# A change to a kernel

A Trainium2 kernel in raw Bass. Each change is traced through the code before it is run; then its result is given, and at the end why.

## The inputs

From the reference program:

~~~python
kernel_name = 'mk_lm_tower_d2_tok_ids512_r4_a0b03f'
~~~

The reference program's inputs, by name, type and shape:

~~~text
x: int32 [4, 512]
itok_BS_0_4999: int32 [4, 512]
fside_BS_numeric_value: float32 [4, 512]
mask_BS_i1_0: int32 [4, 512]
L0_tok_event_table: float32 [5000, 128]
L0_tok_value_table: float32 [1250, 128]
L0_tok_w1: float32 [1, 64]
L0_tok_b1: float32 [64]
L0_tok_w2: float32 [64, 128]
L0_tok_b2: float32 [128]
L0_attn_Wq: float32 [128, 128]
L0_attn_bq: float32 [128]
L0_attn_Wk: float32 [128, 128]
L0_attn_bk: float32 [128]
L0_attn_Wv: float32 [128, 128]
L0_attn_bv: float32 [128]
L0_attn_Wo: float32 [128, 128]
L0_attn_bo: float32 [128]
L0_ffn_Wq: float32 [128, 1024]
L0_ffn_bq: float32 [1024]
L0_ffn_keys: float32 [8, 2, 64, 64]
L0_ffn_w_down: float32 [4096, 128]
L0_ffn_w_up: float32 [4096, 128]
L1_attn_w_q: float32 [128, 512]
L1_attn_w_k: float32 [128, 512]
L1_attn_w_v: float32 [128, 512]
L1_attn_w_out: float32 [512, 128]
L1_attn_b_out: float32 [128]
L1_ffn_gate_weight: float32 [128, 16]
L1_ffn_w1: float32 [16, 128, 128]
L1_ffn_b1: float32 [16, 128]
L1_ffn_w2: float32 [16, 128, 128]
L1_ffn_b2: float32 [16, 128]
~~~

## The kernel

This version passes the check below. Parts that the changes do not touch are left out, as marked.

~~~python
import concourse.bass as bass
from concourse import mybir
from contextlib import ExitStack
def tower(nc, x_idx, val_idx, num_rows, mask_idx, event_table, value_table, tok_w1, tok_b1, tok_w2b2,
          a0_wqkv, a0_bqkv, a0_wo, a0_bo, pk_wqT, pk_bq, pk_keys, pk_down, pk_up,
          a1_wq, a1_wk, a1_wv, a1_wo, a1_bo, moe_gate, moe_w1, moe_b1, moe_w2, moe_b2, out):
    F32, BF16, F32R = mybir.dt.float32, mybir.dt.bfloat16, mybir.dt.float32r
    I32, U32 = mybir.dt.int32, mybir.dt.uint32
    ALU, ACT, AX = mybir.AluOpType, mybir.ActivationFunctionType, mybir.AxisListType
    ds = bass.ds
    P = 128
    B, S, D = 4, 512, 128
    TPB = S // P
    NT = B * TPB
    EPS = 1e-5
    HD = tok_w1.shape[0]
    H = 8
    UNITS = H * TPB
    DH0 = D // H
    AUG = 32
    HPG = P // AUG
    DH1 = 64
    NK, TOP = 64, 8
    HK = H * TOP
    NU, NV = 128, 32
    HALF = P // 2
    GT = 16
    GP = HALF // GT
    IG = 4
    NE, CAP = 16, S // 16 * 2
    EP = 32
    EMB = (0, 4, 5, 6)
    GATED = 9
    with ExitStack() as ctx:
        def sb(name, shape, dt=F32):
            return ctx.enter_context(nc.sbuf_tensor(name, shape, dt))
        def sem(name):
            return ctx.enter_context(nc.semaphore(name))
        bank = [ctx.enter_context(nc.psum_tensor(f"bank{i}", [P, 512], F32))[:, :] for i in range(2)]
        quad = ctx.enter_context(nc.psum_tensor("quad", [P, 4, 512], F32))
        bank += [quad[:, i, :] for i in range(4)]
        bank += [ctx.enter_context(nc.psum_tensor(f"bank{i}", [P, 512], F32))[:, :] for i in (6, 7)]
        h = sb("h", [P, NT * D])
        ident = sb("ident", [P, P])
        ones = sb("ones", [P, P])
        mhalf = sb("mhalf", [P, TPB * H])
        phalf = sb("phalf", [P, TPB * H])
        def h_tile(t):
            return h[:, ds(t * D, D)]
# ... lines 50 to 54 left out
        xnT = sb("xnT", [P, S])
# ... lines 56 to 69 left out
        class Scope:
            def __init__(self):
                self.stack = ExitStack()
            def sb(self, name, shape, dt=F32):
                return self.stack.enter_context(nc.sbuf_tensor(name, shape, dt))
            def close(self):
                self.stack.close()
        class AttentionMemory:
            def __init__(self, n, sc, k_parts):
                self.qT = sc.sb(n + "_qT", [P, H, S], F32R)
                self.kT = sc.sb(n + "_kT", [P, k_parts, H, S], F32R)
                self.v = sc.sb(n + "_v", [P, TPB, H, P], F32R)
                self.eT = sc.sb(n + "_eT", [P, 2, 2, TPB, S], F32R)
                self.e = sc.sb(n + "_e", [P, 3, S])
                self.en = sc.sb(n + "_en", [P, 3, S])
                self.negmax = sc.sb(n + "_negmax", [P, 4])
                self.rowsum = sc.sb(n + "_rowsum", [P, 4])
                self.rrec = sc.sb(n + "_rrec", [P, 4])
# ... lines 88 to 110 left out
        sC = Scope()
        relu_in = sC.sb("relu_in", [P, NV, P])
        vals_t = sC.sb("vals", [P, NV * P])
        vals = vals_t[:].rearrange("p (v t) -> p v t", v=NV)
        one_u_t = sC.sb("one_u", [P, NU, HALF], BF16)
        iota_u_t = sC.sb("iota_u", [P, NU, HALF], BF16)
        one_u, iota_u = one_u_t[:], iota_u_t[:]
        one_v = sC.sb("one_v", [P, NV, HALF], BF16)
        w_v = sC.sb("w_v", [P, 3, NV, HALF], BF16)
        iota8 = sC.sb("iota8", [P, 1, TOP])
        wqT_s = vals_t[:, 0:1024].rearrange("p (h d) -> p h d", h=H)
        keys_s = vals_t[:, 1024:2048].rearrange("p (h n) -> p h n", h=H)
        bqb_s = vals_t[:, 2048:3072].rearrange("p (h t) -> p h t", h=H)
        keyw = sC.sb("keyw", [P, H * P])
        keyb = sC.sb("keyb", [P, H * P])
        sc = sC.sb("sc", [P, H, 2, NK])
        m8 = sC.sb("m8", [P, H, 2, TOP])
        i8 = sC.sb("i8", [P, H, 2, TOP], U32)
        i8f = sC.sb("i8f", [P, H, TOP])
        g_sb = sC.sb("g_sb", [P, 2, GT * NV])
# ... lines 131 to 142 left out
        pT = sC.sb("pT", [P, HALF])
        pres = sC.sb("pres", [P, 2, HALF])
        psp = sC.sb("psp", [P, 3, HALF], BF16)
# ... lines 146 to 172 left out
        consts, v_zero = sem("consts_ready"), sem("v0_cleared")
# ... lines 174 to 179 left out
            def __init__(self, n):
                self.var = sem(n + "_var_ready")
                self.rstd = sem(n + "_rstd_ready")
                self.xn = sem(n + "_xn_ready")
                self.ps = sem(n + "_xnT_in_psum")
                self.sb = sem(n + "_xnT_in_sbuf")
# ... lines 186 to 207 left out
        augT_ps, augT_act, augT_dve = sem("augT_in_psum"), sem("augT_by_act"), sem("augT_by_dve")
        p1_ps, p1_hi, p1_lo = sem("proj1_in_psum"), sem("proj1_hi"), sem("proj1_lo")
        bq_b, kw_ps, kw_sb = sem("bq_spread"), sem("keyw_in_psum"), sem("keyw_in_sbuf")
        sc_ps, sc_raw, sc_sb, best, pexp, uvp_rdy = sem("scores_in_psum"), sem("scores_copied"), sem("scores_ready"), sem("best_ready"), sem("pexp"), sem("uvp_ready")
        uvpT_ps, uvpT_sb, onehot = sem("uvpT_in_psum"), sem("uvpT_in_sbuf"), sem("onehot_ready")
        g_cp, vals_pool = sem("g_copied"), sem("vals_by_pool")
        i8f_rdy = sem("second_index_as_float")
        place_rdy, ext_rdy, psp_rdy, third_w = sem("second_place_one_hot"), sem("second_index_picked"), sem("weight_parts_ready"), sem("third_weight_part")
        g_ps, vals_rdy, in_ps, relu_rdy = sem("g_in_psum"), sem("vals_ready"), sem("inner_in_psum"), sem("relu_ready")
        ffn_ps, ffn_add = sem("ffn_in_psum"), sem("ffn_added")
        lg_ps, lg_sb, lg_exp_in, lg_exp, aff_rdy = sem("gate_in_psum"), sem("gate_max"), sem("gate_exp_in"), sem("gate_exp"), sem("aff_ready")
# ... lines 219 to 224 left out
        def _(sp):
# ... lines 226 to 243 left out
            sp.dma_start(wu_t[:], pk_up).then_inc(ld_exp, 16)
            sp.wait_ge(a0.add, B)
            sp.dma_start(vals_t[:, 0:1024], pk_wqT).then_inc(ld_pk, 16)
            sp.dma_start(vals_t[:, 1024:2048], pk_keys).then_inc(ld_pk, 16)
# ... lines 248 to 261 left out
        def _(pool):
# ... lines 263 to 267 left out
            nc.gpsimd.affine_select(out=ident[:], in_=ident[:], compare_op=ALU.not_equal, fill=1.0, base=0,
                                    pattern=[[-1, P]], channel_multiplier=1).then_inc(consts, 1)
            def gather(b):
                for t in range(b * TPB, (b + 1) * TPB):
                    for rows, idx, table in ((ev_rows, idx_e, event_table), (vv_rows, idx_v, value_table)):
                        nc.gpsimd.indirect_dma_start(
                            out=rows[:, t * D:(t + 1) * D], out_offset=None, in_=table,
                            in_offset=bass.IndirectOffsetOnAxis(ap=idx[:, t:t + 1].bitcast(U32), axis=0)).then_inc(gath[b], 16)
            pool.wait_ge(ld_idx, 32)
            gather(0)
            gather(1)
            def rstd_step(ln, i, n):
                pool.wait_ge(ln.var, i + 1)
                nc.gpsimd.tensor_tensor(rstd[:, 0:n], veps[:, 0:n], mhalf[:, 0:n], ALU.pow).then_inc(ln.rstd, 1)
            def normalise(a, b):
                m = a.mem
                for s in range(UNITS):
                    pool.wait_ge(a.rc, b * UNITS + s + 1)
                    if s >= 3:
                        pool.wait_ge(a.tr, b * UNITS + s - 2)
                    nc.gpsimd.tensor_tensor(m.en[:, s % 3, :], m.e[:, s % 3, :],
                                            m.rrec[:, s % 4:s % 4 + 1].to_broadcast([P, S]),
                                            ALU.mult).then_inc(a.nr, 1)
            def powers0(b):
                rstd_step(lnB, b, TPB)
                if isinstance(b, int) and b == 0:
                    gather(2)
                    gather(3)
                pool.wait_ge(sig2, b + 1)
                nc.gpsimd.tensor_tensor(st0[:, 2], st0[:, 1], phalf[:].rearrange("p (j h) -> p j h", j=TPB),
                                        ALU.pow).then_inc(sigma, 1)
# ... lines 299 to 302 left out
            normalise(a0, B - 1)
            pool.wait_ge(a0.add, B)
            nc.gpsimd.iota(iota_u, [[1, NU], [0, HALF]], base=0, channel_multiplier=0,
                           allow_small_or_imprecise_dtypes=True).then_inc(consts, 1)
            nc.gpsimd.iota(iota8[:], [[0, 1], [1, TOP]], base=0, channel_multiplier=0,
                           allow_small_or_imprecise_dtypes=True).then_inc(consts, 1)
            def scores_bias(t):
                for q in range(2):
                    pool.wait_ge(sc_raw, t * 2 + q + 1)
                    part = sc[:, 4 * q:4 * q + 4].rearrange("p h a n -> p (h a n)")
                    nc.gpsimd.tensor_tensor(part, part, keyb[:, q * 512:(q + 1) * 512], ALU.add).then_inc(sc_sb, 1)
            def pick_second(t):
                pool.wait_ge(i8f_rdy, t + 1)
                pool.wait_ge(place_rdy, t + 1)
                nc.gpsimd.tensor_tensor(ext[:, 1].rearrange("p (h k) a -> p h k a", h=H),
                                        ext[:, 1].rearrange("p (h k) a -> p h k a", h=H),
                                        i8f[:].unsqueeze(2).to_broadcast([P, H, TOP, TOP]),
                                        ALU.mult).then_inc(ext_rdy, 1)
            def third_part(t):
                pool.wait_ge(psp_rdy, t + 1)
                for n in range(2):
                    tok = slice(n * HALF // 2, (n + 1) * HALF // 2)
                    nc.gpsimd.tensor_tensor(w_v[:, 2, :, tok], one_v[:, :, tok],
                                            psp[:, 2, tok].unsqueeze(1).to_broadcast([P, NV, HALF // 2]),
                                            ALU.mult).then_inc(third_w, 1)
            def weigh_second(t):
                for c in range(GP):
                    pool.wait_ge(g_cp, t * GP + c + 1)
                    span = slice(HALF + c * GT, HALF + (c + 1) * GT)
                    nc.gpsimd.tensor_tensor(vals[:, :, span], relu_in[:, :, span],
                                            g_sb[:, c % 2, :].rearrange("p (t v) -> p v t", v=NV),
                                            ALU.mult).then_inc(vals_pool, 1)
            rstd_step(lnC, 0, 1)
            scores_bias(0)
            pick_second(0)
            rstd_step(lnC, 1, 1)
            third_part(0)
            scores_bias(1)
            with pool.Fori(0, NT - 2) as t:
                weigh_second(t)
                pick_second(t + 1)
                rstd_step(lnC, t + 2, 1)
                third_part(t + 1)
                scores_bias(t + 2)
            weigh_second(NT - 2)
            pick_second(NT - 1)
            third_part(NT - 1)
            weigh_second(NT - 1)
            rstd_step(lnD, 0, TPB)
            with pool.Fori(0, B - 1) as b:
# ... lines 353 to 358 left out
        def _(act):
            def copy_xnT(ln, i, n=S, src=None, dst=None):
                act.wait_ge(ln.ps, i + 1)
                nc.scalar.copy(xnT[:, 0:n] if dst is None else dst,
                               bank[7][:, 0:n]).then_inc(ln.sb, 1)
            def attention(a, b, next_ln=None):
                m = a.mem
                def exp(s):
                    act.wait_ge(a.mx, b * UNITS + s + 1)
                    if s >= 3:
                        act.wait_ge(a.nr, b * UNITS + s - 2)
                    nc.scalar.activation(m.e[:, s % 3, :], bank[s % 2][:, :], ACT.Exp,
                                         bias=m.negmax[:, s % 4:s % 4 + 1],
                                         accum_out=m.rowsum[:, s % 4:s % 4 + 1]).then_inc(a.ex, 1)
                def expT_hi(s):
                    hd, j = s // TPB, s % TPB
                    act.wait_ge(a.tr, b * UNITS + s + 1)
                    if j == 0 and hd >= 2:
                        act.wait_ge(a.pv, b * UNITS + TPB * (hd - 1))
                    nc.scalar.copy(m.eT[:, hd % 2, 0, :, j * P:(j + 1) * P],
                                   bank[2 + s % 2].rearrange("p (c n) -> p c n", c=TPB)).then_inc(a.hi, 1)
                def outT(g):
                    act.wait_ge(a.pv, b * UNITS + TPB * a.group * (g + 1))
                    nc.scalar.copy(a.oT[:, g, :], bank[4 + g % 2]).then_inc(a.ots, 1)
                for s in range(UNITS + 9):
                    if s < UNITS:
                        exp(s)
                    if 0 <= s - 3 < UNITS:
                        expT_hi(s - 3)
                    done = s - 8
                    if done > 0 and done % (TPB * a.group) == 0:
                        outT(done // (TPB * a.group) - 1)
                    if s == UNITS + 4 and next_ln is not None:
                        copy_xnT(next_ln, b + 1)
# ... lines 393 to 396 left out
            def heads0(b):
                act.wait_ge(qkv_sb, b * TPB + TPB)
                nc.scalar.square(k2, k4).then_inc(squares, 1)
                nc.scalar.copy(ka[:, :, :, 0:DH0], k4)
                act.wait_ge(dev_rdy, b + 1)
                nc.scalar.square(dev2, dev).then_inc(squares, 1)
                nc.scalar.square(q2, q4).then_inc(squares, 1)
                act.drain()
                act.wait_ge(k_aug_rdy, b + 1)
                nc.scalar.copy(k_st[:, :, :, 0, :].bitcast(F32R), k_aug[:].unsqueeze(2).to_broadcast([P, TPB * H, 2, AUG])).then_inc(st_hi, 1)
                act.wait_ge(v_zero, 1)
                for a in range(HPG):
                    last = nc.scalar.copy(mB.v[:, :, a:H:HPG, a * AUG:a * AUG + DH0],
                                          qkv0[:, :, 2 * D:].rearrange("p j (g a d) -> p j g a d", a=HPG, d=DH0)[:, :, :, a, :])
                last.then_inc(v0_hi, 1)
                for n in range(H):
                    act.wait_ge(augT_ps, b * 2 * H + n + 1)
                    nc.scalar.copy(mB.kT[:, 0, n, :], bank[n % 4][:, :]).then_inc(augT_act, 1)
                    if n == 3:
                        act.wait_ge(nf, b + 1)
                        nc.scalar.activation(st0[:, 6], st0[:, 5], ACT.Exp, scale=-1.0).then_inc(enf, 1)
                act.wait_ge(aug, b + 1)
                nc.scalar.copy(q_st[:, :, 0:2, :].bitcast(F32R), q_aug[:].unsqueeze(2).to_broadcast([P, TPB * H, 2, AUG])).then_inc(st_hi, 1)
                for n in range(0, H, 2):
                    act.wait_ge(augT_ps, b * 2 * H + H + n + 1)
                    nc.scalar.copy(mB.qT[:, n, :], bank[n % 4][:, :]).then_inc(augT_act, 1)
            copy_xnT(lnB, 0)
            heads0(0)
            with act.Fori(0, B - 1) as b:
                attention(a0, b, lnB)
                heads0(b + 1)
            attention(a0, B - 1)
            for n, (dst, src) in enumerate(((keyw, 0), (keyw, 1), (keyb, 2), (keyb, 3))):
                act.wait_ge(kw_ps, n + 1)
                nc.scalar.copy(dst[:, (src % 2) * 512:(src % 2) * 512 + 512], bank[src][:, :]).then_inc(kw_sb, 1)
            def relu_inner(t):
                if not (isinstance(t, int) and t == 0):
                    act.wait_ge(vals_rdy, t * GP)
                    act.wait_ge(vals_pool, t * GP)
                for g in range(NV // IG):
                    act.wait_ge(in_ps, t * (NV // IG) + g + 1)
                    nc.scalar.activation(relu_in[:, IG * g:IG * g + IG, :],
                                         bank[g % 2][:, :].rearrange("p (v t) -> p v t", v=IG),
                                         ACT.Relu).then_inc(relu_rdy, 1)
            def softmax_exp(t):
                act.wait_ge(best, t + 1)
                nc.scalar.activation(pe_[:], pe_[:], ACT.Exp).then_inc(pexp, 1)
            def copy_xnT_tile(t):
                if not (isinstance(t, int) and t == 0):
                    act.wait_ge(in_ps, t * (NV // IG))
                copy_xnT(lnC, t, P)
            def copy_uvpT(t):
                act.wait_ge(uvpT_ps, t + 1)
                for dst, c in ((uT, 1), (vT, 2), (pT, 3)):
                    for q in range(2):
                        last = nc.scalar.copy(dst[q * HALF:(q + 1) * HALF, :],
                                              bank[7][q * HALF:(q + 1) * HALF,
                                                      c * P + q * HALF:c * P + (q + 1) * HALF])
                last.then_inc(uvpT_sb, 1)
            def copy_scores(t):
                if not (isinstance(t, int) and t == 0):
                    act.wait_ge(best, t)
                for q in range(2):
                    act.wait_ge(sc_ps, t * 2 + q + 1)
                    nc.scalar.copy(sc[:, 4 * q:4 * q + 4].rearrange("p h a n -> p (h a n)"),
                                   bank[q][:, :]).then_inc(sc_raw, 1)
            def second_index(t):
                act.wait_ge(best, t + 1)
                if not (isinstance(t, int) and t == 0):
                    act.wait_ge(ext_rdy, t)
                nc.scalar.copy(i8f[:], i8[:, :, 1, :]).then_inc(i8f_rdy, 1)
            def copy_weights(t):
                for c in range(GP):
                    act.wait_ge(g_ps, t * GP + c + 1)
                    if c >= 2:
                        act.wait_ge(vals_pool, t * GP + c - 1)
                    nc.scalar.copy(g_sb[:, c % 2, :], quad[:, 2 * (c % 2) + 1, :]).then_inc(g_cp, 1)
            copy_xnT_tile(0)
            copy_scores(0)
            relu_inner(0)
# ... lines 477 to 495 left out
            def heads1(b):
                for n in range(2 * H + TPB):
                    act.wait_ge(p1_ps, b * (2 * H + TPB) + n + 1)
                    src = bank[n % 4][:, :]
                    if n < H:
                        nc.scalar.mul(mD.qT[:, n, :], src, a1.scale).then_inc(p1_hi, 1)
                    elif n < 2 * H:
                        nc.scalar.copy(mD.kT[:, 0, n - H, :], src).then_inc(p1_hi, 1)
                    else:
                        nc.scalar.copy(mD.v[:, n - 2 * H, :, 0:DH1],
                                       src.rearrange("p (h d) -> p h d", h=H)).then_inc(p1_hi, 1)
            copy_xnT(lnD, 0)
            heads1(0)
# ... lines 509 to 512 left out
            for b in range(B):
                act.wait_ge(lnE.ps, b + 1)
                nc.scalar.copy(xnT[:], bank[7][:, :])
                nc.scalar.copy(xnT_all[:, b * S:(b + 1) * S], bank[7][:, :]).then_inc(lnE.sb, 1)
            act.wait_ge(lg_exp_in, 1)
            nc.scalar.activation(logit, logit, ACT.Exp).then_inc(lg_exp, 1)
            def gelu(b, e):
                act.wait_ge(hid_ps, b * NE + e + 1)
                if isinstance(b, int) and b == 0 and e < 2:
                    pass
                else:
                    act.wait_ge(y_ps, b * NE + e - 1)
                nc.scalar.activation(hidT[:, e % 2, :], bank[e % 2][:, :], ACT.Gelu_apprx_tanh,
                                     bias=b1e[:, e:e + 1]).then_inc(hid_sb, 1)
            def keep_y0(e):
                act.wait_ge(y_ps, e + 1)
                nc.scalar.copy(y0[:, e, :], bank[2 + e % 2]).then_inc(y0_sb, 1)
            gelu(0, 0)
            act.wait_ge(affT_ps, 1)
# ... lines 532 to 543 left out
        def _(dve):
            V = nc.vector
            def ln_stats(ln, first, n):
                for j in range(n):
                    V.bn_stats(stats[:, j, :], h_tile(first + j))
                dve.drain()
                for j in range(n):
                    V.bn_aggr(mv[:, j, :], stats[:, j, :])
                dve.drain()
                V.tensor_scalar(veps[:, 0:n], mv[:, 0:n, 1], EPS, None, ALU.add).then_inc(ln.var, 1)
            def ln_scale(ln, i, first, n):
                if ln is lnE and i:
                    dve.wait_ge(ln.ps, i)
                dve.wait_ge(ln.rstd, i + 1)
                for j in range(n):
                    last = V.tensor_scalar(xn[:, j, :], h_tile(first + j), mv[:, j, 0:1], rstd[:, j:j + 1],
                                           ALU.subtract, ALU.mult)
                last.then_inc(ln.xn, 1)
            def layer_norm(ln, i, first, n):
                ln_stats(ln, first, n)
                ln_scale(ln, i, first, n)
            def attention(a, b, next_ln=None):
                m = a.mem
                def rowmax(s):
                    dve.wait_ge(a.qk, b * UNITS + s + 1)
                    V.tensor_reduce(m.negmax[:, s % 4:s % 4 + 1], bank[s % 2][:, :], AX.X, ALU.max,
                                    negate=True).then_inc(a.mx, 1)
                def invert(s):
                    dve.wait_ge(a.ex, b * UNITS + s + 1)
                    if s >= 4:
                        dve.wait_ge(a.nr, b * UNITS + s - 3)
                    V.reciprocal(m.rrec[:, s % 4:s % 4 + 1], m.rowsum[:, s % 4:s % 4 + 1]).then_inc(a.rc, 1)
                def expT_lo(s):
                    hd, j = s // TPB, s % TPB
                    dve.wait_ge(a.hi, b * UNITS + s + 1)
                    part = m.eT[:, hd % 2, :, :, j * P:(j + 1) * P]
                    V.tensor_tensor(part[:, 1], bank[2 + s % 2].rearrange("p (c n) -> p c n", c=TPB),
                                    part[:, 0].bitcast(F32), ALU.subtract).then_inc(a.lo, 1)
                for s in range(UNITS + 4):
                    if s < UNITS:
                        rowmax(s)
                    if 0 <= s - 1 < UNITS:
                        invert(s - 1)
                    if 0 <= s - 4 < UNITS:
                        expT_lo(s - 4)
                    if s == UNITS and next_ln is not None:
                        ln_stats(next_ln, (b + 1) * TPB, TPB)
                    if s == UNITS + 2 and next_ln is not None:
                        ln_scale(next_ln, b + 1, (b + 1) * TPB, TPB)
            def residual(a, b):
                dve.wait_ge(a.proj, b + 1)
                V.tensor_tensor(h[:, ds(b * S, S)], h[:, ds(b * S, S)], bank[6], ALU.add).then_inc(a.add, 1)
# ... lines 596 to 604 left out
            def embed(b):
                span = slice(b * S, (b + 1) * S)
                dve.wait_ge(emb_ps, b + 1)
                V.tensor_tensor(h[:, span].rearrange("p (j d) -> p j d", j=TPB),
                                bank[EMB[b]][:, :].rearrange("p (j d) -> p j d", j=TPB),
                                mask_f[:, b * TPB:(b + 1) * TPB].unsqueeze(2).to_broadcast([P, TPB, D]), ALU.mult)
                dve.wait_ge(gath[b], 16 * 2 * TPB)
                V.tensor_tensor(ev_rows[:, span], ev_rows[:, span], vv_rows[:, span], ALU.add)
                dve.drain()
                V.tensor_tensor(h[:, span], h[:, span], ev_rows[:, span], ALU.add).then_inc(h_ready, 1)
                dve.drain()
            def heads0(b, before=None):
                def wide(s):
                    return st0[:, s].unsqueeze(3).to_broadcast([P, TPB, H, DH0])
# ... lines 619 to 687 left out
            dve.wait_ge(ld_pk, 48)
            V.tensor_copy(bqb_s, bq_s[:].unsqueeze(2).to_broadcast([P, H, P])).then_inc(bq_b, 1)
            def half_max():
                for n in range(2 * H):
                    V.max(m8[:, n // 2, n % 2, :], sc[:, n // 2, n % 2, :])
                dve.drain()
            def half_index(q):
                for n in range(q * H, q * H + H):
                    V.max_index(i8[:, n // 2, n % 2, :], m8[:, n // 2, n % 2, :], sc[:, n // 2, n % 2, :])
            def pair_scores():
                V.tensor_tensor(pair_s[:], m8[:, :, 0, :].unsqueeze(3).to_broadcast([P, H, TOP, TOP]),
                                m8[:, :, 1, :].unsqueeze(2).to_broadcast([P, H, TOP, TOP]), ALU.add)
            def pair_best():
                for n in range(H):
                    V.max(b8[:, n, :], pair_s[:, n].rearrange("p a b -> p (a b)"))
                dve.drain()
                V.tensor_tensor(pe_[:], b8[:], b8[:, :, 0:1].to_broadcast([P, H, TOP]),
                                ALU.subtract).then_inc(best, 1)
                for n in range(H):
                    V.max_index(bi[:, n, :], b8[:, n, :], pair_s[:, n].rearrange("p a b -> p (a b)"))
                dve.drain()
            def expert_numbers(t):
                flat = bi[:].rearrange("p h k -> p (h k)")
                V.tensor_scalar(bab[:, 1], flat, TOP - 1, None, ALU.bitwise_and)
                V.tensor_scalar(bab[:, 0], flat, 3, None, ALU.logical_shift_right)
                dve.wait_ge(pexp, t + 1)
                V.tensor_reduce(pz[:, 0], pe_[:], AX.X, ALU.add)
                dve.drain()
                for s in (1, 0):
                    last = V.tensor_tensor(ext[:, s], bab[:, s].unsqueeze(2).to_broadcast([P, HK, TOP]),
                                           iota8[:].to_broadcast([P, HK, TOP]), ALU.is_equal)
                    if s:
                        last.then_inc(place_rdy, 1)
                V.reciprocal(pz[:, 1], pz[:, 0])
                dve.drain()
# ... lines 723 to 729 left out
                V.tensor_reduce(ij[:, 0], ext[:, 0], AX.X, ALU.add)
                dve.wait_ge(ext_rdy, t + 1)
                V.tensor_reduce(ij[:, 1], ext[:, 1], AX.X, ALU.add)
                dve.drain()
# ... lines 734 to 738 left out
                V.scalar_tensor_tensor(uvp[:, 1], jhi[:].unsqueeze(1).to_broadcast(both), -float(NV),
                                       ij[:, 1:2].to_broadcast(both), ALU.mult, ALU.add).then_inc(uvp_rdy, 1)
            def one_hots(t, meanwhile=None):
                dve.wait_ge(uvpT_sb, t + 1)
                V.tensor_copy(psp[:, 0], pT[:])
                V.tensor_tensor(one_v[:], iota_u[:, 0:NV, :], vT[:].unsqueeze(1).to_broadcast([P, NV, HALF]),
                                ALU.is_equal)
                dve.drain()
                V.tensor_tensor(pres[:, 0], pT[:], psp[:, 0], ALU.subtract)
                V.tensor_tensor(w_v[:, 0], one_v[:], psp[:, 0].unsqueeze(1).to_broadcast([P, NV, HALF]), ALU.mult)
                if meanwhile is not None:
                    meanwhile()
                dve.drain()
                V.tensor_copy(psp[:, 1], pres[:, 0])
                dve.drain()
                V.tensor_tensor(psp[:, 2], pres[:, 0], psp[:, 1], ALU.subtract).then_inc(psp_rdy, 1)
                V.tensor_tensor(w_v[:, 1], one_v[:], psp[:, 1].unsqueeze(1).to_broadcast([P, NV, HALF]), ALU.mult)
                for c in range(GP):
                    tok = slice(c * GT, (c + 1) * GT)
                    V.tensor_tensor(one_u[:, :, tok], iota_u[:, :, tok],
                                    uT[:, tok].unsqueeze(1).to_broadcast([P, NU, GT]),
                                    ALU.is_equal).then_inc(onehot, 1)
            def weigh(t, c):
                dve.wait_ge(g_ps, t * GP + c + 1)
                if c == 0:
                    dve.wait_ge(relu_rdy, (t + 1) * (NV // IG))
                span = slice(c * GT, (c + 1) * GT)
                V.tensor_tensor(vals[:, :, span], relu_in[:, :, span],
                                quad[:, 2 * (c % 2), :].rearrange("p (t v) -> p v t", v=NV),
                                ALU.mult).then_inc(vals_rdy, 1)
            def ffn_residual(t):
                dve.wait_ge(ffn_ps, t + 1)
                V.tensor_tensor(h_tile(t), h_tile(t), bank[6][:, 0:D], ALU.add).then_inc(ffn_add, 1)
            dve.wait_ge(kw_sb, 4)
            dve.wait_ge(consts, 3)
            layer_norm(lnC, 0, 0, 1)
            dve.wait_ge(sc_sb, 2)
            ln_stats(lnC, 1, 1)
            half_max()
# ... lines 778 to 784 left out
            def spread_and_best(t):
                dve.wait_ge(sc_sb, 2 * (t + 2))
                weigh(t, 0)
                half_max()
# ... lines 789 to 809 left out
            def heads1(b, before=None):
                for n in range(2 * H + TPB):
# ... lines 812 to 815 left out
                    if n < H:
                        half = mD.qT[DH1:P, n, :]
                        V.scalar_tensor_tensor(half, src[DH1:P, :], a1.scale, half.bitcast(F32),
                                               ALU.mult, ALU.subtract).then_inc(p1_lo, 1)
                    elif n < 2 * H:
                        V.tensor_tensor(mD.kT[:, 1, n - H, :], src, mD.kT[:, 0, n - H, :].bitcast(F32),
                                        ALU.subtract).then_inc(p1_lo, 1)
                    else:
                        part = mD.v[:, n - 2 * H, :, :]
                        V.tensor_tensor(part[:, :, DH1:P], src.rearrange("p (h d) -> p h d", h=H),
                                        part[:, :, 0:DH1].bitcast(F32), ALU.subtract).then_inc(p1_lo, 1)
            layer_norm(lnD, 0, 0, TPB)
            heads1(0)
# ... lines 829 to 868 left out
            def add_y0(e):
                for j in range(TPB):
                    last = V.scalar_tensor_tensor(h[:, j * D:(j + 1) * D], y0[:, e, j * D:(j + 1) * D],
                                                  gN[:, j * P + e:j * P + e + 1], h[:, j * D:(j + 1) * D],
                                                  ALU.mult, ALU.add)
                return last
# ... lines 875 to 897 left out
        def _(pe):
            mm, tp = nc.tensor.matmul, nc.tensor.transpose
            def transpose_xn(ln, i, n=TPB):
                pe.wait_ge(ln.xn, i + 1)
                for j in range(n):
                    last = tp(bank[7][:, j * P:(j + 1) * P], xn[:, j, :], ident[:])
                last.then_inc(ln.ps, 1)
            def attention(a, b, logits, next_ln=None):
                m = a.mem
                def expT(s):
                    pe.wait_ge(a.nr, b * UNITS + s + 1)
                    if s >= 2:
                        pe.wait_ge(a.lo, b * UNITS + s - 1)
                    for c in range(TPB):
                        last = tp(bank[2 + s % 2][:, c * P:(c + 1) * P], m.en[:, s % 3, c * P:(c + 1) * P], ident[:])
                    last.then_inc(a.tr, 1)
                def pv(s):
                    hd, c = s // TPB, s % TPB
                    g = hd // a.group
                    if c == 0:
                        pe.wait_ge(a.lo, b * UNITS + TPB * (hd + 1))
                    if s % (TPB * a.group) == 0 and g >= 2:
                        pe.wait_ge(a.ots, b * a.groups + g - 1)
                    for part in range(2):
                        last = mm(bank[4 + g % 2], m.v[:, c, hd, :], m.eT[:, hd % 2, part, c, :],
                                  start=(hd % a.group == 0 and c == 0 and part == 0),
                                  stop=(hd % a.group == a.group - 1 and c == TPB - 1 and part == 1))
                    last.then_inc(a.pv, 1)
                for s in range(UNITS + 8):
                    if s < UNITS:
                        if s >= 2:
                            pe.wait_ge(a.ex, b * UNITS + s - 1)
                        logits(s)
                    if 0 <= s - 3 < UNITS:
                        expT(s - 3)
                    if s >= 8:
                        pv(s - 8)
                    if s == UNITS + 3 and next_ln is not None:
                        transpose_xn(next_ln, b + 1)
            def project(a, b, wo, bo):
                pe.wait_ge(a.ots, b * a.groups + a.groups)
                for j in range(TPB):
                    dst = bank[6][:, j * D:(j + 1) * D]
                    for g in range(a.groups):
                        mm(dst, a.oT[:, g, j * P:(j + 1) * P], wo(g), start=(g == 0), stop=False)
                    last = mm(dst, ones[0:1, :], bo, start=False, stop=True)
                last.then_inc(a.proj, 1)
            pe.wait_ge(ld_tok, 80)
            pe.wait_ge(tanh_done, B + 1)
            for b in range(B):
# ... lines 948 to 950 left out
                last.then_inc(emb_ps, 1)
            pe.wait_ge(consts, 1)
            pe.wait_ge(ld_a0, 64)
            def logits0(s):
                hd, j = s // TPB, s % TPB
                mm(bank[s % 2][:, :], mB.qT[:, hd, j * P:(j + 1) * P], mB.kT[:, 0, hd, :],
                   start=True, stop=True).then_inc(a0.qk, 1)
            def project0(b):
                project(a0, b, lambda g: wo0[:, g, :], bo0[:])
            def heads0(b, before=None):
                pe.wait_ge(lnB.sb, b + 1)
                for j in range(TPB):
                    mm(bank[j][:, 0:3 * D], xnT[:, j * P:(j + 1) * P], wqkv0[:], start=True, stop=True).then_inc(qkv_ps, 1)
                if before is not None:
                    project0(before)
                pe.wait_ge(qkv_sb, b * TPB + TPB)
                for n in range(2 * H):
                    if n % H == 0:
                        pe.wait_ge(st_lo, 2 * b + n // H + 1)
                    if n >= 4:
                        if n - 4 < H or n % 2 == 0:
                            pe.wait_ge(augT_act, b * 12 + (n - 3 if n - 4 < H else H + (n - 4 - H) // 2 + 1))
                        else:
                            pe.wait_ge(augT_dve, b * 4 + (n - 4 - H) // 2 + 1)
                    for j in range(TPB):
                        row = j * H + n % H
                        src = q_st[:, row, :, :].rearrange("p q a -> p (q a)") if n >= H else \
                            k_st[:, row, :, :, :].rearrange("p q r a -> p (q r a)")
                        last = tp(bank[n % 4][:, j * P:(j + 1) * P], src, ident[:])
                    last.then_inc(augT_ps, 1)
                pe.wait_ge(v0_lo, b + 1)
                pe.wait_ge(augT_act, b * 12 + 12)
                pe.wait_ge(augT_dve, b * 4 + 4)
# ... lines 984 to 992 left out
            for k, lhs in enumerate((wqT_s, bqb_s)):
                for q in range(2):
                    for n in range(H // 2):
                        hd = q * (H // 2) + n
                        last = mm(bank[2 * k + q][:, n * P:(n + 1) * P], lhs[:, hd, :], keys_s[:, hd, :],
                                  start=True, stop=True)
                    last.then_inc(kw_ps, 1)
            pe.wait_ge(kw_sb, 4)
            pe.wait_ge(ld_exp, 32)
            def scores(t):
                pe.wait_ge(lnC.sb, t + 1)
                if not (isinstance(t, int) and t == 0):
                    pe.wait_ge(relu_rdy, t * (NV // IG))
                for q in range(2):
                    mm(bank[q][:, :], xnT[:, 0:P], keyw[:, q * 512:(q + 1) * 512],
                       start=True, stop=True).then_inc(sc_ps, 1)
            def transpose_uvp(t):
                pe.wait_ge(uvp_rdy, t + 1)
                for n in range(3):
                    last = tp(bank[7][:, (n + 1) * P:(n + 2) * P], uvp[:, n].rearrange("p q k -> p (q k)"), ident[:])
                last.then_inc(uvpT_ps, 1)
            def inner(t):
                for g in range(NV // IG):
                    if g < 2:
                        pe.wait_ge(sc_raw, t * 2 + g + 1)
                    else:
                        pe.wait_ge(relu_rdy, t * (NV // IG) + g - 1)
                    for q in range(IG):
                        last = mm(bank[g % 2][:, q * P:(q + 1) * P], wd[:, IG * g + q, :], xnT[:, 0:P],
                                  start=True, stop=True)
                    last.then_inc(in_ps, 1)
            def spread(t):
                for c in range(GP):
                    pe.wait_ge(onehot, t * GP + c + 1)
                    if c % 2 == 0:
                        pe.wait_ge(third_w, 2 * t + c // 2 + 1)
                    if c >= 2:
                        pe.wait_ge(vals_rdy, t * GP + c - 1)
                        pe.wait_ge(g_cp, t * GP + c - 1)
                    for i in range(GT):
                        for q in range(2):
                            rows = slice(q * HALF, (q + 1) * HALF)
                            tok = c * GT + i
                            for s in range(3):
                                last = mm(quad[:, 2 * (c % 2) + q, i * NV:(i + 1) * NV], one_u[rows, :, tok],
                                          w_v[rows, s, :, tok], start=(s == 0), stop=(s == 2))
                    last.then_inc(g_ps, 1)
            def combine(t, between=None):
                pe.wait_ge(vals_rdy, (t + 1) * GP)
                pe.wait_ge(vals_pool, (t + 1) * GP)
                for v in range(NV):
                    if v == 3 * NV // 4 and between is not None:
                        between()
                    last = mm(bank[6][:, 0:D], vals[:, v, :], wu[:, v, :], start=(v == 0), stop=(v == NV - 1))
                last.then_inc(ffn_ps, 1)
            def next_scores(t):
                pe.wait_ge(uvpT_sb, t)
                transpose_xn(lnC, t, 1)
                scores(t)
# ... lines 1052 to 1067 left out
            def logits1(s):
                hd, j = s // TPB, s % TPB
                for part in range(2):
                    last = mm(bank[s % 2][:, :], mD.qT[:, hd, j * P:(j + 1) * P], mD.kT[:, part, hd, :],
                              start=(part == 0), stop=(part == 1))
                last.then_inc(a1.qk, 1)
            def project1(b):
                pe.wait_ge(ld_wo1, 16)
                project(a1, b, lambda g: wo1[:, g, :], bo1[:])
# ... lines 1077 to 1108 left out
            def up(b, e):
                if not (isinstance(b, int) and b == 0 and e < 2):
                    pe.wait_ge(hid_sb, b * NE + e - 1)
                mm(bank[e % 2][:, :], w1e[:, e, :], xnT_all[:, ds(b * S, S)], start=True, stop=True).then_inc(hid_ps, 1)
            def down(b, e):
                pe.wait_ge(hid_sb, b * NE + e + 1)
                for j in range(TPB):
                    last = mm(bank[2 + e % 2][:, j * D:(j + 1) * D], hidT[:, e % 2, j * P:(j + 1) * P], w2e[:, e, :],
                              start=True, stop=True)
                last.then_inc(y_ps, 1)
            def b2_term(b):
                if b >= 2:
                    pe.wait_ge(y_add, b - 1)
                for j in range(TPB):
                    last = mm(bank[4 + b % 2][:, j * D:(j + 1) * D], gT[b * EP:(b + 1) * EP, j * P:(j + 1) * P],
                              b2e[b * EP:(b + 1) * EP, :], start=True, stop=True)
                last.then_inc(b2_ps, 1)
# ... lines 1126 to 1151 left out
_OUT = ((4, 512, 128), "float32")
def kernel(**inputs):
# ... lines 1154 to 1157 left out
    P, H, NK = 128, 8, 64
    c = np.ascontiguousarray
    def twice(w):
        return c(np.broadcast_to(w.reshape(P, 8, 1, 64), (P, 8, 2, 64))).reshape(P, 1024)
# ... lines 1162 to 1200 left out
    aps = {k: nc.dram_tensor("in_" + k, a.shape, mybir.dt.from_np(a.dtype), kind="ExternalInput").ap()
           for k, a in arrays.items()}
    out = nc.dram_tensor("out_0", _OUT[0], mybir.dt.float32, kind="ExternalOutput").ap()
# ... lines 1204 to 1207 left out
~~~

## The check

Each version is built for the chip and then run in the instruction-level simulator with its race detector on. The run must end, and the outputs must be finite and agree with the reference within bounds. A version can fail by a data race, a semaphore race, a deadlock, NaN or inf, wrong values, a read of memory that it has not written, or a refusal by the build. The simulator fills memory that was never written with NaN and refuses most reads of bytes that still belong to an earlier tile.

## Change 1, to the kernel above

~~~diff
--- before.py
+++ after.py
@@ -40,6 +40,11 @@
         quad = ctx.enter_context(nc.psum_tensor("quad", [P, 4, 512], F32))
         bank += [quad[:, i, :] for i in range(4)]
         bank += [ctx.enter_context(nc.psum_tensor(f"bank{i}", [P, 512], F32))[:, :] for i in (6, 7)]
+        def weigh_args(c, k, bank_copy):
+            tok = slice(c * GT + k * GT // 2, c * GT + (k + 1) * GT // 2)
+            return (vals.rearrange("p v (q t) -> p v q t", q=2)[:, :, :, tok],
+                    relu_in[:].rearrange("p v (q t) -> p v q t", q=2)[:, :, :, tok],
+                    bank_copy.rearrange("p (t q v) -> p v q t", q=2, v=NV), ALU.mult)
         h = sb("h", [P, NT * D])
         ident = sb("ident", [P, P])
         ones = sb("ones", [P, P])
@@ -116,13 +121,14 @@
         iota_u_t = sC.sb("iota_u", [P, NU, HALF], BF16)
         one_u, iota_u = one_u_t[:], iota_u_t[:]
         one_v = sC.sb("one_v", [P, NV, HALF], BF16)
-        w_v = sC.sb("w_v", [P, 3, NV, HALF], BF16)
+        w_v = sC.sb("w_v", [P, 3, 2, NV, HALF], BF16)
         iota8 = sC.sb("iota8", [P, 1, TOP])
         wqT_s = vals_t[:, 0:1024].rearrange("p (h d) -> p h d", h=H)
         keys_s = vals_t[:, 1024:2048].rearrange("p (h n) -> p h n", h=H)
         bqb_s = vals_t[:, 2048:3072].rearrange("p (h t) -> p h t", h=H)
         keyw = sC.sb("keyw", [P, H * P])
-        keyb = sC.sb("keyb", [P, H * P])
+        keyb = sC.sb("keyb", [1, 2, H * P], F32R)
+        ones_r = sC.sb("ones_r", [1, P], F32R)
         sc = sC.sb("sc", [P, H, 2, NK])
         m8 = sC.sb("m8", [P, H, 2, TOP])
         i8 = sC.sb("i8", [P, H, 2, TOP], U32)
@@ -208,11 +214,12 @@
         augT_ps, augT_act, augT_dve = sem("augT_in_psum"), sem("augT_by_act"), sem("augT_by_dve")
         p1_ps, p1_hi, p1_lo = sem("proj1_in_psum"), sem("proj1_hi"), sem("proj1_lo")
         bq_b, kw_ps, kw_sb = sem("bq_spread"), sem("keyw_in_psum"), sem("keyw_in_sbuf")
-        sc_ps, sc_raw, sc_sb, best, pexp, uvp_rdy = sem("scores_in_psum"), sem("scores_copied"), sem("scores_ready"), sem("best_ready"), sem("pexp"), sem("uvp_ready")
+        sc_ps, sc_sb, best, pexp, uvp_rdy = sem("scores_in_psum"), sem("scores_in_sbuf"), sem("best_ready"), sem("pexp"), sem("uvp_ready")
         uvpT_ps, uvpT_sb, onehot = sem("uvpT_in_psum"), sem("uvpT_in_sbuf"), sem("onehot_ready")
         g_cp, vals_pool = sem("g_copied"), sem("vals_by_pool")
+        kb_lo = sem("keyb_lo")
         i8f_rdy = sem("second_index_as_float")
-        place_rdy, ext_rdy, psp_rdy, third_w = sem("second_place_one_hot"), sem("second_index_picked"), sem("weight_parts_ready"), sem("third_weight_part")
+        place_rdy, ext_rdy, psp_rdy, w_second = sem("second_place_one_hot"), sem("second_index_picked"), sem("weight_parts_ready"), sem("second_half_weights")
         g_ps, vals_rdy, in_ps, relu_rdy = sem("g_in_psum"), sem("vals_ready"), sem("inner_in_psum"), sem("relu_ready")
         ffn_ps, ffn_add = sem("ffn_in_psum"), sem("ffn_added")
         lg_ps, lg_sb, lg_exp_in, lg_exp, aff_rdy = sem("gate_in_psum"), sem("gate_max"), sem("gate_exp_in"), sem("gate_exp"), sem("aff_ready")
@@ -306,11 +313,8 @@
                            allow_small_or_imprecise_dtypes=True).then_inc(consts, 1)
             nc.gpsimd.iota(iota8[:], [[0, 1], [1, TOP]], base=0, channel_multiplier=0,
                            allow_small_or_imprecise_dtypes=True).then_inc(consts, 1)
-            def scores_bias(t):
-                for q in range(2):
-                    pool.wait_ge(sc_raw, t * 2 + q + 1)
-                    part = sc[:, 4 * q:4 * q + 4].rearrange("p h a n -> p (h a n)")
-                    nc.gpsimd.tensor_tensor(part, part, keyb[:, q * 512:(q + 1) * 512], ALU.add).then_inc(sc_sb, 1)
+            nc.gpsimd.memset(w_v[:], 0.0)
+            nc.gpsimd.memset(ones_r[:].bitcast(F32), 1.0).then_inc(consts, 1)
             def pick_second(t):
                 pool.wait_ge(i8f_rdy, t + 1)
                 pool.wait_ge(place_rdy, t + 1)
@@ -318,35 +322,33 @@
                                         ext[:, 1].rearrange("p (h k) a -> p h k a", h=H),
                                         i8f[:].unsqueeze(2).to_broadcast([P, H, TOP, TOP]),
                                         ALU.mult).then_inc(ext_rdy, 1)
-            def third_part(t):
+            def weights_second(t):
+                pool.drain()
                 pool.wait_ge(psp_rdy, t + 1)
                 for n in range(2):
                     tok = slice(n * HALF // 2, (n + 1) * HALF // 2)
-                    nc.gpsimd.tensor_tensor(w_v[:, 2, :, tok], one_v[:, :, tok],
-                                            psp[:, 2, tok].unsqueeze(1).to_broadcast([P, NV, HALF // 2]),
-                                            ALU.mult).then_inc(third_w, 1)
+                    for k in range(3):
+                        last = nc.gpsimd.tensor_tensor(w_v[HALF:P, k, 1, :, tok], one_v[HALF:P, :, tok],
+                                                       psp[HALF:P, k, tok].unsqueeze(1).to_broadcast([HALF, NV, HALF // 2]),
+                                                       ALU.mult)
+                    last.then_inc(w_second, 1)
+                pool.drain()
             def weigh_second(t):
                 for c in range(GP):
                     pool.wait_ge(g_cp, t * GP + c + 1)
-                    span = slice(HALF + c * GT, HALF + (c + 1) * GT)
-                    nc.gpsimd.tensor_tensor(vals[:, :, span], relu_in[:, :, span],
-                                            g_sb[:, c % 2, :].rearrange("p (t v) -> p v t", v=NV),
-                                            ALU.mult).then_inc(vals_pool, 1)
+                    nc.gpsimd.tensor_tensor(*weigh_args(c, 1, g_sb[:, c % 2, :])).then_inc(vals_pool, 1)
             rstd_step(lnC, 0, 1)
-            scores_bias(0)
             pick_second(0)
             rstd_step(lnC, 1, 1)
-            third_part(0)
-            scores_bias(1)
+            weights_second(0)
             with pool.Fori(0, NT - 2) as t:
                 weigh_second(t)
                 pick_second(t + 1)
                 rstd_step(lnC, t + 2, 1)
-                third_part(t + 1)
-                scores_bias(t + 2)
+                weights_second(t + 1)
             weigh_second(NT - 2)
             pick_second(NT - 1)
-            third_part(NT - 1)
+            weights_second(NT - 1)
             weigh_second(NT - 1)
             rstd_step(lnD, 0, TPB)
             with pool.Fori(0, B - 1) as b:
@@ -426,9 +428,12 @@
                 attention(a0, b, lnB)
                 heads0(b + 1)
             attention(a0, B - 1)
-            for n, (dst, src) in enumerate(((keyw, 0), (keyw, 1), (keyb, 2), (keyb, 3))):
+            for n in range(2):
                 act.wait_ge(kw_ps, n + 1)
-                nc.scalar.copy(dst[:, (src % 2) * 512:(src % 2) * 512 + 512], bank[src][:, :]).then_inc(kw_sb, 1)
+                nc.scalar.copy(keyw[:, n * 512:(n + 1) * 512], bank[n][:, :]).then_inc(kw_sb, 1)
+            for n in range(2):
+                act.wait_ge(kw_ps, n + 3)
+                nc.scalar.copy(keyb[:, 0, n * 512:(n + 1) * 512], bank[2 + n][0:1, :]).then_inc(kw_sb, 1)
             def relu_inner(t):
                 if not (isinstance(t, int) and t == 0):
                     act.wait_ge(vals_rdy, t * GP)
@@ -459,7 +464,7 @@
                 for q in range(2):
                     act.wait_ge(sc_ps, t * 2 + q + 1)
                     nc.scalar.copy(sc[:, 4 * q:4 * q + 4].rearrange("p h a n -> p (h a n)"),
-                                   bank[q][:, :]).then_inc(sc_raw, 1)
+                                   bank[q][:, :]).then_inc(sc_sb, 1)
             def second_index(t):
                 act.wait_ge(best, t + 1)
                 if not (isinstance(t, int) and t == 0):
@@ -741,18 +746,20 @@
             def one_hots(t, meanwhile=None):
                 dve.wait_ge(uvpT_sb, t + 1)
                 V.tensor_copy(psp[:, 0], pT[:])
+                dve.drain()
+                V.tensor_tensor(pres[:, 0], pT[:], psp[:, 0], ALU.subtract)
+                dve.drain()
+                V.tensor_copy(psp[:, 1], pres[:, 0])
+                dve.drain()
+                V.tensor_tensor(psp[:, 2], pres[:, 0], psp[:, 1], ALU.subtract)
                 V.tensor_tensor(one_v[:], iota_u[:, 0:NV, :], vT[:].unsqueeze(1).to_broadcast([P, NV, HALF]),
-                                ALU.is_equal)
-                dve.drain()
-                V.tensor_tensor(pres[:, 0], pT[:], psp[:, 0], ALU.subtract)
-                V.tensor_tensor(w_v[:, 0], one_v[:], psp[:, 0].unsqueeze(1).to_broadcast([P, NV, HALF]), ALU.mult)
+                                ALU.is_equal).then_inc(psp_rdy, 1)
                 if meanwhile is not None:
                     meanwhile()
                 dve.drain()
-                V.tensor_copy(psp[:, 1], pres[:, 0])
-                dve.drain()
-                V.tensor_tensor(psp[:, 2], pres[:, 0], psp[:, 1], ALU.subtract).then_inc(psp_rdy, 1)
-                V.tensor_tensor(w_v[:, 1], one_v[:], psp[:, 1].unsqueeze(1).to_broadcast([P, NV, HALF]), ALU.mult)
+                for k in range(3):
+                    V.tensor_tensor(w_v[0:HALF, k, 0], one_v[0:HALF],
+                                    psp[0:HALF, k].unsqueeze(1).to_broadcast([HALF, NV, HALF]), ALU.mult)
                 for c in range(GP):
                     tok = slice(c * GT, (c + 1) * GT)
                     V.tensor_tensor(one_u[:, :, tok], iota_u[:, :, tok],
@@ -762,15 +769,15 @@
                 dve.wait_ge(g_ps, t * GP + c + 1)
                 if c == 0:
                     dve.wait_ge(relu_rdy, (t + 1) * (NV // IG))
-                span = slice(c * GT, (c + 1) * GT)
-                V.tensor_tensor(vals[:, :, span], relu_in[:, :, span],
-                                quad[:, 2 * (c % 2), :].rearrange("p (t v) -> p v t", v=NV),
-                                ALU.mult).then_inc(vals_rdy, 1)
+                V.tensor_tensor(*weigh_args(c, 0, quad[:, 2 * (c % 2), :])).then_inc(vals_rdy, 1)
             def ffn_residual(t):
                 dve.wait_ge(ffn_ps, t + 1)
                 V.tensor_tensor(h_tile(t), h_tile(t), bank[6][:, 0:D], ALU.add).then_inc(ffn_add, 1)
-            dve.wait_ge(kw_sb, 4)
-            dve.wait_ge(consts, 3)
+            for n in range(2):
+                dve.wait_ge(kw_sb, n + 3)
+                part = keyb[:, :, n * 512:(n + 1) * 512]
+                V.tensor_tensor(part[:, 1], bank[2 + n][0:1, :], part[:, 0].bitcast(F32), ALU.subtract).then_inc(kb_lo, 1)
+            dve.wait_ge(consts, 4)
             layer_norm(lnC, 0, 0, 1)
             dve.wait_ge(sc_sb, 2)
             ln_stats(lnC, 1, 1)
@@ -998,14 +1005,18 @@
                                   start=True, stop=True)
                     last.then_inc(kw_ps, 1)
             pe.wait_ge(kw_sb, 4)
+            pe.wait_ge(kb_lo, 2)
+            pe.wait_ge(consts, 4)
             pe.wait_ge(ld_exp, 32)
             def scores(t):
                 pe.wait_ge(lnC.sb, t + 1)
                 if not (isinstance(t, int) and t == 0):
                     pe.wait_ge(relu_rdy, t * (NV // IG))
                 for q in range(2):
-                    mm(bank[q][:, :], xnT[:, 0:P], keyw[:, q * 512:(q + 1) * 512],
-                       start=True, stop=True).then_inc(sc_ps, 1)
+                    span = slice(q * 512, (q + 1) * 512)
+                    mm(bank[q][:, :], xnT[:, 0:P], keyw[:, span], start=True, stop=False)
+                    mm(bank[q][:, :], ones_r[:], keyb[:, 0, span], start=False, stop=False)
+                    mm(bank[q][:, :], ones_r[:], keyb[:, 1, span], start=False, stop=True).then_inc(sc_ps, 1)
             def transpose_uvp(t):
                 pe.wait_ge(uvp_rdy, t + 1)
                 for n in range(3):
@@ -1014,7 +1025,7 @@
             def inner(t):
                 for g in range(NV // IG):
                     if g < 2:
-                        pe.wait_ge(sc_raw, t * 2 + g + 1)
+                        pe.wait_ge(sc_sb, t * 2 + g + 1)
                     else:
                         pe.wait_ge(relu_rdy, t * (NV // IG) + g - 1)
                     for q in range(IG):
@@ -1025,17 +1036,17 @@
                 for c in range(GP):
                     pe.wait_ge(onehot, t * GP + c + 1)
                     if c % 2 == 0:
-                        pe.wait_ge(third_w, 2 * t + c // 2 + 1)
+                        pe.wait_ge(w_second, 2 * t + c // 2 + 1)
                     if c >= 2:
                         pe.wait_ge(vals_rdy, t * GP + c - 1)
                         pe.wait_ge(g_cp, t * GP + c - 1)
                     for i in range(GT):
-                        for q in range(2):
-                            rows = slice(q * HALF, (q + 1) * HALF)
-                            tok = c * GT + i
-                            for s in range(3):
-                                last = mm(quad[:, 2 * (c % 2) + q, i * NV:(i + 1) * NV], one_u[rows, :, tok],
-                                          w_v[rows, s, :, tok], start=(s == 0), stop=(s == 2))
+                        half_pair = GT // 2
+                        out_cols = slice(i % half_pair * 2 * NV, (i % half_pair + 1) * 2 * NV)
+                        for k in range(3):
+                            last = mm(quad[:, 2 * (c % 2) + i // half_pair, out_cols], one_u[:, :, c * GT + i],
+                                      w_v[:, k, :, :, c * GT + i].rearrange("p q v -> p (q v)"),
+                                      start=(k == 0), stop=(k == 2))
                     last.then_inc(g_ps, 1)
             def combine(t, between=None):
                 pe.wait_ge(vals_rdy, (t + 1) * GP)
~~~

### Trace

1. The hunks, in order.
- `weigh_args`: views of `vals`, `relu_in` and a bank copy, shape [P,32,2,8].
- `w_v` becomes [P,3,2,32,64] bf16; `keyb` becomes [1,2,1024] F32R; `ones_r` is new.
- Semaphores: `sc_raw` goes, `kb_lo` is new, `third_w` becomes `w_second`.
- Pool: `scores_bias` is removed. Memsets of `w_v` and `ones_r` add a fourth `consts` increment. `weights_second` writes `w_v[64:128,k,1]`. `weigh_second` uses `weigh_args`.
- ACT: `keyb[:,0]` is copied from row 0 of banks 2 and 3; `copy_scores` increments `sc_sb`.
- DVE: `one_hots` is reordered and writes `w_v[0:64,k,0]`; `weigh` uses `weigh_args`; `keyb[:,1]` is computed.
- PE: two new waits, three matmuls per score bank, `inner` waits on `sc_sb`, `spread` uses 128 rows and 64 columns.

2. Space. `w_v` grows from 12288 to 24576 bytes, `keyb` from 4096 to 8192, and `ones_r` adds 512: 16896 bytes per partition. The printed tensors of `sC` sum to about 122 KiB. Other allocations are left out, so the total cannot be formed.

3. Bias path. Is row 0 of banks 2 and 3 enough? `bqb_s` is `bq_s` broadcast over t, so every output row of `mm(bank[2*k+q], lhs[:, hd, :], keys_s...)` at k=1 is equal. `kw_ps` reaches 3 for bank 2 and 4 for bank 3, which matches `act.wait_ge(kw_ps, n + 3)`. `kw_sb` counts 1 and 2 for `keyw`, 3 and 4 for `keyb[:,0]`. DVE at n=0 waits 3 and reads bank 2 while ACT may read bank 3, a different bank. At n=1 DVE waits 4. PE waits `kb_lo` 2 before it reads `keyb[:,1]` and before `spread` overwrites quad 0 and 1, which are banks 2 and 3.

4. `scores`. `start=True` on the `keyw` matmul clears the bits of bank q and sets all 512 columns on 128 partitions. The two K=1 matmuls have M=128 and N=512, and they add hi and lo. Both operands start at partition 0, so all three start in the same row group, and both are F32R. `ones_r` is written through `.bitcast(F32)` with 1.0 and PE waits `consts` 4. Must an F32R operand be produced as F32R? The Trainium skill does not say; this stays an open build risk and not a finding.

5. `consts`. The printed increments are `affine_select` (1), two iotas (2, 3) and the `ones_r` memset (4), all on Pool. The `w_v` memset has no increment. Can DVE write `w_v[0:64,k,0]` while that memset still runs? The Trainium skill ("GPSIMD Engine Reference") states that every core takes each instruction in turn and that completion needs all eight, idle cores included. Count 4 thus follows each core's share of the `w_v` memset. The same page warns that consecutive Pool instructions are no barrier; the Pool write into `w_v` comes after `pool.drain()` at the head of `weights_second`. Both memsets come after `pool.wait_ge(a0.add, B)`, like the iotas.

6. `one_hots`. Each read of a fresh DVE result has a drain before it: `psp[:,0]`, drain, `pres`, drain, `psp[:,1]`, drain, `psp[:,2]`. The reads of `one_v` and `psp[:,2]` in the k loop follow the fourth drain. `psp_rdy` rides on the `one_v` instruction, the last of the writers that Pool needs. Both inputs start at partition 0 on DVE and at 64 on Pool.

7. `w_second` counts. There are two increments per tile. t=0: c=0 waits 1 (tokens 0–31, read at c=0,1), c=2 waits 2 (tokens 32–63). t=7: 15 and 16. t=15: 31 and 32. Pool calls `weights_second` for 0, for 1..14 in the loop and for 15, which gives 32. The DVE half of `w_v` is written before the first `onehot` increment, which `spread` awaits. For reuse, `weigh(t,3)` waits `g_ps` 4t+4, and Pool's next write waits `psp_rdy` t+2. The order of `weigh` and `one_hots(t+1)` lies in lines left out.

8. `spread` values. Partitions 0–63 hold token `tok`, partitions 64–127 hold token 64+tok. `w_v[0:64,k,1]` and `w_v[64:128,k,0]` are written only by the memset and stay zero, so column block q sums only half q. The `(q v)` merge needs stride q = 32·64 = 2048, and v has stride 64 and count 32, so it merges.
- c=0, i=0: quad 0, columns 0–63.
- c=0, i=7: quad 0, columns 448–511.
- c=0, i=8: quad 1, columns 0–63.
- c=3, i=15: quad 3, columns 448–511, token 63.

Each group of three ends before the next `start`, which clears bits and leaves data, so finished columns survive. All 512 columns of both banks are written.

9. `weigh_args`. A column is t·64+q·32+v, which is `(t q v)` with t=8. With k=0, DVE takes tokens 16c..16c+7 from `quad[:, 2*(c%2)]`, filled by i=0..7. With k=1, Pool takes 16c+8..16c+15 from `g_sb`, the ACT copy of the odd bank, filled by i=8..15. Pool reads SBUF only. All three views have three free dimensions [32,2,8]. Over c=0..3 and q=0,1 the two engines cover all 128 tokens once, on disjoint elements. `combine` waits for both counts at 4(t+1). The names `vals` and `relu_in` are resolved at call time, after `sC` defines them.

10. Waits that left with `scores_bias`. Pool no longer waits on `sc_raw`. Did `weigh_second` lean on it for `relu_in`? It waits `g_cp`, raised by ACT, the engine that writes `relu_in`; `relu_inner(0)` is printed before any `copy_weights`, and the later ACT order is left out. DVE's `sc_sb` wait used to imply Pool progress. The buffers they share have their own waits: `ln.rstd` in `ln_scale`, `ext_rdy` in `expert_numbers`, and `w_second` through `g_ps`. `relu_inner` waits `vals_pool` 4t, which guards `relu_in` and the `g_sb` slots.

11. `sc_sb` now has ACT as its only source, two per tile. `inner(0)` waits 1 and 2, `inner(15)` waits 31 and 32; DVE waits 2, then 2(t+2). `copy_scores` keeps `wait_ge(best, t)` before it overwrites `sc`. For cycles: Pool lost waits, `psp_rdy` fires earlier in `one_hots`, `kb_lo` depends only on `kw_sb`, and `consts` 4 depends only on `a0.add`. None of these waits on a later PE step.

12. Weighing. The printed lines show no certain fault: counts match at the first, middle and last tiles, and the layouts agree. The riskiest new access is DVE's write of `w_v[0:64,k,0]` after the unsignalled memset, closed by `dve.wait_ge(consts, 4)`. The remaining possibilities rank as a build refusal over the F32R K=1 operands or space, then a reported race on that memset. The version is expected to pass.

Verdict before the run: it passes the check (chance of passing: 62 in 100).

### Result

The version passed the check.

## Why change 1 passed

A near version failed with a data race:

~~~text
PsumBankConflict: PSUM bank conflict (core 0): DVE READ(quad) and the earlier Activation READ(quad) both use PSUM bank 2, partitions 0-31, and nothing orders them: the earlier instruction is Activation instruction #391 and engine DVE is only synchronized with Activation instructions through #390.
Prior Instruction I-1432 : ACT TensorCopy wait:S[g_in_psum]>=R[Activation_tmp_1429] out=[dt.float32@g_sb_set:[[1024, 128], [1, 512]]] in=[dt.float32@quad_set+32:[[2048, 128], [64, 16], [1, 32]]]  update:S[g_copied]++1
[cut]
~~~

From that version to this one:

~~~diff
--- before.py
+++ after.py
@@ -41,6 +41,9 @@
         bank += [quad[:, i, :] for i in range(4)]
         bank += [ctx.enter_context(nc.psum_tensor(f"bank{i}", [P, 512], F32))[:, :] for i in (6, 7)]
-        def spread_out(c, q):
-            return quad[:, 2 * (c % 2):2 * (c % 2) + 2, :].rearrange("p k (t q v) -> p (k t) q v", q=2, v=NV)[:, :, q, :]
+        def weigh_args(c, k, bank_copy):
+            tok = slice(c * GT + k * GT // 2, c * GT + (k + 1) * GT // 2)
+            return (vals.rearrange("p v (q t) -> p v q t", q=2)[:, :, :, tok],
+                    relu_in[:].rearrange("p v (q t) -> p v q t", q=2)[:, :, :, tok],
+                    bank_copy.rearrange("p (t q v) -> p v q t", q=2, v=NV), ALU.mult)
         h = sb("h", [P, NT * D])
         ident = sb("ident", [P, P])
@@ -334,8 +337,5 @@
                 for c in range(GP):
                     pool.wait_ge(g_cp, t * GP + c + 1)
-                    span = slice(HALF + c * GT, HALF + (c + 1) * GT)
-                    nc.gpsimd.tensor_tensor(vals[:, :, span], relu_in[:, :, span],
-                                            g_sb[:, c % 2, :].rearrange("p (t v) -> p v t", v=NV),
-                                            ALU.mult).then_inc(vals_pool, 1)
+                    nc.gpsimd.tensor_tensor(*weigh_args(c, 1, g_sb[:, c % 2, :])).then_inc(vals_pool, 1)
             rstd_step(lnC, 0, 1)
             pick_second(0)
@@ -476,5 +476,5 @@
                     if c >= 2:
                         act.wait_ge(vals_pool, t * GP + c - 1)
-                    nc.scalar.copy(g_sb[:, c % 2, :].rearrange("p (t v) -> p t v", v=NV), spread_out(c, 1)).then_inc(g_cp, 1)
+                    nc.scalar.copy(g_sb[:, c % 2, :], quad[:, 2 * (c % 2) + 1, :]).then_inc(g_cp, 1)
             copy_xnT_tile(0)
             copy_scores(0)
@@ -770,8 +770,5 @@
                 if c == 0:
                     dve.wait_ge(relu_rdy, (t + 1) * (NV // IG))
-                span = slice(c * GT, (c + 1) * GT)
-                V.tensor_tensor(vals[:, :, span], relu_in[:, :, span],
-                                spread_out(c, 0).rearrange("p t v -> p v t"),
-                                ALU.mult).then_inc(vals_rdy, 1)
+                V.tensor_tensor(*weigh_args(c, 0, quad[:, 2 * (c % 2), :])).then_inc(vals_rdy, 1)
             def ffn_residual(t):
                 dve.wait_ge(ffn_ps, t + 1)
~~~

The place most exposed is the evacuation of `quad`. The new `spread` puts both token halves side by side, 64 columns per token pair, so each bank holds both halves. DVE's `weigh` and ACT's `copy_weights` wait on the same `g_ps` count; their other printed waits (`relu_rdy` at c=0, `vals_pool` at c>=2) do not order one against the other for the same c. They are safe because they read different banks: `out_cols` with `quad[:, 2 * (c % 2) + i // half_pair, ...]` sends i=0..7 to the even bank and i=8..15 to the odd one, DVE reads `quad[:, 2 * (c % 2), :]`, ACT reads `quad[:, 2 * (c % 2) + 1, :]`, and `weigh_args` splits the work by token instead of by half. The original kernel had the same bank split, by q.

The near version split by q through `spread_out`, which spans both banks. I-1432 reads `quad_set+32` with `[64, 16], [1, 32]`: 16 steps of 64 cover 1024 columns, two banks, and DVE read the q=0 columns of the same banks; the message names bank 2. The rule stands in the message and in the Trainium skill ("PSUM — Partial Sum Buffer"): two engines on one bank and quadrant collide, read against read and on disjoint columns too. Behaviour of this version on the chip: not run.

The trace in hindsight. One number in step 2 is wrong: the printed tensors of `sC` sum to 117664 bytes after the change, about 115 KiB and not 122; the verdict does not rest on it. Steps 8 and 9 decided it: they placed DVE on the even bank and ACT's copy on the odd one, though the trace posed a read-against-read collision only for the key bias in banks 2 and 3 (step 3), never for the evacuation of `spread`'s output, and step 12 named the `w_v` memset as riskiest. The result settles three doubts for the build and simulator only: the space total of step 2, the F32R operand of step 4, and the unsignalled memset of step 5. Steps 2, 7 and 10 rested on left-out lines: the other allocations, the order of `weigh` and `one_hots`, and the later ACT order.

To carry over. When a change re-lays a matmul output that ScalarE and VectorE evacuate after the same semaphore, list the PSUM banks each engine's access pattern spans; disjoint columns in a shared bank and quadrant still collide.
